# A change to a kernel

A Trainium2 kernel in Tile. Each change is traced through the code before it is run; then its result is given, and at the end why.

## The inputs

From the reference program:

~~~python
kernel_name = 'mk_flamingo_gated_d4_seqx_r8_c6f1cf'
~~~

The reference program's inputs, by name, type and shape:

~~~text
x: float32 [4, 256, 128]
ctx_1024: float32 [4, 256, 128]
mask_BxSxS2_bk0: bool [4, 256, 256]
g_xattn: float32 [4]
g_ffn: float32 [4]
L0_xattn_Wq: float32 [128, 128]
L0_xattn_Wk: float32 [128, 128]
L0_xattn_Wv: float32 [128, 128]
L0_xattn_Wo: float32 [128, 128]
L0_ffn_W_Q: float32 [128, 128]
L0_ffn_W_K: float32 [128, 128]
L0_ffn_W_O: float32 [128, 128]
L0_ffn_W_inv: float32 [128, 128]
L0_ffn_V_fwd: float32 [8, 128, 64]
L0_ffn_W_fwd: float32 [8, 128, 64]
L0_ffn_U_fwd: float32 [8, 128, 64]
L0_ffn_b_fwd: float32 [8, 128]
L0_ffn_V_inv: float32 [8, 128, 64]
L0_ffn_W_inv_exp: float32 [8, 128, 64]
L0_ffn_U_inv: float32 [8, 128, 64]
L0_ffn_b_inv: float32 [8, 128]
L0_ffn_router_w1: float32 [128, 128]
L0_ffn_router_b1: float32 [128]
L0_ffn_router_w2: float32 [8, 128]
L0_ffn_router_b2: float32 [8]
L0_ffn_alpha_bi: float32 []
L0_ffn_expert_bias: float32 [8]
L1_xattn_Wq: float32 [1024, 128]
L1_xattn_Wkv: float32 [2048, 128]
L1_xattn_Wo: float32 [128, 1024]
L1_xattn_nbias: float32 [1]
L1_ffn_centroids: float32 [8, 128]
L1_ffn_gamma: float32 [8, 128]
L1_ffn_beta: float32 [8, 128]
L1_ffn_W1: float32 [8, 512, 128]
L1_ffn_b1: float32 [8, 512]
L1_ffn_W2: float32 [8, 128, 512]
L1_ffn_b2: float32 [8, 128]
L2_ffn_kernel: float32 [128, 128]
L2_ffn_bias: float32 [128]
L2_ffn_a: float32 [128, 16]
L2_ffn_b: float32 [16, 128]
L3_xattn_ln_l_w: float32 [128]
L3_xattn_ln_l_b: float32 [128]
L3_xattn_ln_c_w: float32 [128]
L3_xattn_ln_c_b: float32 [128]
L3_xattn_Wq: float32 [128, 1024]
L3_xattn_Wkv: float32 [128, 2048]
L3_xattn_Wo: float32 [1024, 128]
L3_xattn_bo: float32 [128]
L3_ffn_gate_w: float32 [8, 128]
L3_ffn_gate_k: float32 [8, 128, 512]
L3_ffn_up_k: float32 [8, 128, 512]
L3_ffn_down_k: float32 [8, 512, 128]
L3_ffn_sh_gate: float32 [128, 256]
L3_ffn_sh_up: float32 [128, 256]
L3_ffn_sh_down: float32 [256, 128]
~~~

## The kernel

This version passes the check below. Parts that the changes do not touch are left out, as marked.

~~~python
import math
from contextlib import ExitStack
import numpy as np
import concourse.bass as bass
import concourse.tile as tile
from concourse import bass_isa, mybir
from concourse._compat import with_exitstack
from concourse.masks import make_identity
F32 = mybir.dt.float32
U8 = mybir.dt.uint8
I32 = mybir.dt.int32
AF = mybir.ActivationFunctionType
# ... lines 13 to 18 left out
GT = G * T
GN = G * S
H = 16
E = 8
EPS = 1e-5
SCALE8 = 1.0 / math.sqrt(8.0)
FEATS, PAIRS, VALUES = 20, 7, 5
BLOCK = P
# ... lines 27 to 41 stand in the diff
        return [ps_mm([P, 512], f"{name}_{i}") for i in range(2)]
    def feat(name):
        return work.tile([P, GN], F32, tag="feat", name=name, bufs=FEATS)
    def feat2(name):
        return feat(name).rearrange("p (c q) -> p c q", c=2)
    def pair(shape, name):
# ... lines 48 to 57 stand in the diff
                nc.vector.tensor_scalar(dst, src, scale, None, ALU.mult)
        elif scale is None:
# ... lines 60 to 65 stand in the diff
        nc.sync.dma_start(out=x[b], in_=a["x"][b].rearrange("(t p) d -> p t d", p=P))
    def load_ctx(b):
        nc.scalar.dma_start(out=ctxT[:, b * S : (b + 1) * S], in_=a["ctxT"][:, b * S : (b + 1) * S])
    def load(name, shape, src, tag=None):
        t = wts.tile(shape, F32, tag=tag or name, name=name, bufs=1)
        nc.sync.dma_start(out=t, in_=src)
        return t
    def expert_weights(name, width, src):
        t = wts.tile([P, E, 1024], F32, tag="wexp", name=name, bufs=1)
        for e in range(E):
            nc.sync.dma_start(out=t[:, e, 0:width], in_=src[e])
        return t
    wide0 = wts.tile([P, 16, 512], F32, tag="wexp", name="wide0", bufs=1)
    def load_wide(i, src, down=False, queue=nc.sync):
        t = wide0[:, i, :]
        if down:
            t = t.rearrange("p (c d) -> p c d", c=4)
            src = src.rearrange("(c p) d -> p c d", p=P)
        queue.dma_start(out=t, in_=src)
# ... lines 85 to 87 left out
    wk0 = load_wide(1, a["L0x_WkT"], queue=nc.scalar).rearrange("d (c m) -> d c m", c=4)
# ... lines 89 to 91 left out
    early = wts.tile([P, 7, D], F32, tag="small", name="early", bufs=1)
# ... lines 93 to 99 left out
    gates = const.tile([P, 8], F32, name="gates")
    nc.scalar.dma_start(out=gates[:, 0:4], in_=a["g_xattn"].partition_broadcast(P))
    nc.scalar.dma_start(out=gates[:, 4:8], in_=a["g_ffn"].partition_broadcast(P))
    f0 = {n: load_early(2 + i, n) for i, n in enumerate(("L0f_WQT", "L0f_WKT", "L0f_WinvT", "L0f_WOT", "L0f_w1T"))}
    f0v, f0w, f0u, f0b = [], [], [], []
    for br, (v, w, u, bb) in enumerate(
        (("L0f_V_fwd", "L0f_W_fwd", "L0f_U_fwd", "L0f_b_fwd"), ("L0f_W_inv_exp", "L0f_V_inv", "L0f_U_inv", "L0f_b_inv"))
    ):
        f0v.append(load_wide(2 + 3 * br, a[v]))
        f0w.append(load_wide(3 + 3 * br, a[w]))
        f0u.append(load_wide(4 + 3 * br, a[u], down=True))
        f0b.append(load(bb, [E, D], a[bb]))
# ... lines 112 to 116 left out
    ctx_tm = load("ctx_tm", [P, B, T, D], a["ctx"].rearrange("b (t p) d -> p b t d", p=P))
    maskT = wts.tile([P, B, T, S], U8, name="maskT")
# ... lines 119 to 127 left out
    wb2 = wts.tile([17, D], F32, name="wb2")
# ... lines 129 to 131 left out
    lnlb = load("lnlb", [P, 1], a["L3x_ln_l_b"])
    lncw = load("lncw", [P, 1], a["L3x_ln_c_w"])
    lncb = load("lncb", [P, 1], a["L3x_ln_c_b"])
# ... lines 135 to 141 stand in the diff
        out=tri, in_=tri, pattern=[[1, S]], compare_op=ALU.is_ge, fill=0.0, base=0, channel_multiplier=-1
    )
    neghalf = const.tile([P, T], F32, name="neghalf")
    nc.gpsimd.memset(neghalf, -0.5)
    ones = const.tile([1, P], F32, name="ones")
# ... lines 147 to 150 left out
    ones8 = const.tile([P, 1], F32, name="ones8")
    nc.vector.tensor_tensor(row8, row8, ident.rearrange("p (j e) -> p j e", j=4), ALU.mult)
    nc.vector.tensor_reduce(ones8, row8.rearrange("p j e -> p (j e)"), AX.X, ALU.add)
    nmx = []
    for i in range(2):
        nmx.append([const.tile([P, T, 4, 32], F32, name=f"nmx{i}_{k}") for k in range(2)])
        for t in nmx[i]:
            nc.gpsimd.memset(t, 0.0)
    def values8(name):
        return work.tile([P, T, H, 32], F32, tag="va", name=f"va_{name}", bufs=VALUES)
# ... lines 161 to 163 left out
    idx8 = const.tile([P, GT, E], F32, name="idx8")
    pick = const.tile([P, 4, 32], F32, name="pick")
    below = const.tile([P, E, E], F32, name="below")
    nth = const.tile([1, 16, E], F32, name="nth")
    spare = const.tile([1, 8], F32, name="spare")
    zero = const.tile([P, D], F32, name="zero")
    nval = const.tile([P, T], F32, name="nval")
    tg = const.tile([P, 8], F32, name="tg")
    gn0 = const.tile([P, T], F32, name="gn0")
    rbias0 = const.tile([P, E], F32, name="rbias0")
    def small_constants():
        nc.gpsimd.iota(idx8, pattern=[[0, GT], [1, E]], base=-E, channel_multiplier=0, allow_small_or_imprecise_dtypes=True)
        nc.gpsimd.memset(pick, 0.0)
        for i in range(4):
            nc.gpsimd.memset(pick[:, i, i : i + 1], 1.0)
        nc.gpsimd.memset(pick[:, 0, 4:32], 1.0)
        nc.gpsimd.memset(below, float(BLOCK))
        nc.gpsimd.affine_select(
            out=below, in_=below, pattern=[[1, E], [-1, E]], compare_op=ALU.is_gt, fill=0.0, base=0, channel_multiplier=0
        )
        nc.gpsimd.iota(nth, pattern=[[1, 16], [0, E]], base=0, channel_multiplier=0, allow_small_or_imprecise_dtypes=True)
        nc.gpsimd.memset(zero, 0.0)
        nc.gpsimd.iota(nval, pattern=[[P, T]], base=1, channel_multiplier=1, allow_small_or_imprecise_dtypes=True)
        nc.scalar.activation(tg, gates, AF.Tanh)
        rn = const.tile([P, T], F32, name="rn")
        nc.vector.reciprocal(rn, nval)
# ... lines 190 to 213 stand in the diff
        st = small.tile([P, n, 6], F32, tag="bnst", name=f"st_{name}")
        mv = small.tile([P, n, 2], F32, tag="bnmv", name=f"mv_{name}")
        for t in range(n):
            nc.vector.bn_stats(st[:, t, :], src[:, t, :])
        for t in range(n):
            nc.vector.bn_aggr(mv[:, t, :], st[:, t, :])
        ve = small.tile([P, n], F32, tag="bnve", name=f"ve_{name}")
        nc.gpsimd.tensor_scalar(ve, mv[:, :, 1], EPS, None, ALU.add)
        rs = small.tile([P, n], F32, tag="bnrs", name=f"rs_{name}")
        nc.gpsimd.tensor_tensor(rs, ve, neghalf, ALU.pow)
        yield 3.0
        for t in range(n):
            o, i = dst(t), src[:, t, :]
            if len(o.shape) > 2:
                i = i.rearrange("p (c j e) -> p c j e", c=4, j=4)
            nc.vector.tensor_scalar(o, i, mv[:, t, 0:1], rs[:, t : t + 1], ALU.subtract, ALU.mult)
        yield HOP
    def normed(src, name, tag="ln"):
        o = work.tile([P, T, D], F32, tag=tag, name=name, bufs={"fe": 4, "ne": 3}.get(tag, 2))
        yield from layernorm(src, lambda t: o[:, t, :], name)
        return o
    def transposed(dst, src, name):
        pt = ps_mm([P, S], f"pt_{name}")
        for t in range(T):
            nc.tensor.transpose(pt[:, t * P : (t + 1) * P], src[:, t, :], ident)
        evac(dst, pt)
        yield HOP
    def project(w, src, name):
        pp = ps_mm([P, GN], f"pp_{name}")
        nc.tensor.matmul(pp, lhsT=w, rhs=src, start=True, stop=True)
# ... lines 244 to 246 left out
    def attention8(b, start, finish, layer):
        rows = [slice(32 * j, 32 * j + 32) for j in range(4)]
        class Batch:
            def __init__(self, b):
                self.b, self.name = b, f"a{layer}_{b}"
                self.qp, self.kp, self.va, steps = start(b)
                self.begun = Stream(steps)
                self.oT, self.qm = {}, {}
                self.nmx = nmx.pop()
            def scores(self, c):
                self.sc = [ps_mm([P, T, S], f"sc_{self.name}_{c}_{j}") for j in range(4)]
                for qt in range(T):
                    for j, r in enumerate(rows):
# ... lines 260 to 266 left out
            def maxima(self, c):
                for j in range(4):
                    nc.vector.tensor_reduce(self.nmx[c % 2][:, :, j, 8], self.sc[j], AX.X, ALU.max, negate=True)
            def less_max(self, c):
                pm = ps_mm([P, S], f"pm_{self.name}_{c}")
                for t in range(T):
                    nc.tensor.transpose(
                        pm[:, t * P : (t + 1) * P], self.nmx[c % 2][:, t].rearrange("p j e -> p (j e)"), ident
# ... lines 275 to 278 left out
            def weights(self, c):
                st = [ps_mm([P, T, S], f"st_{self.name}_{c}_{j}") for j in range(4)]
                for kt in range(T):
                    for j, r in enumerate(rows):
# ... lines 283 to 290 left out
                for n in range(2):
                    pw = pair([P, 2, T, S], f"pw_{self.name}_{c}_{n}")
                    for i in range(2):
                        nc.scalar.activation(pw[:, i], st[2 * n + i], AF.Exp, scale=SCALE8)
                    out.append(pw)
                return out
            def values(self, c, pw):
                po = ps_mm([P, S], f"po_{self.name}_{c}")
                for kt in range(T):
                    for j, r in enumerate(rows):
                        nc.tensor.matmul(
                            po[r, :],
                            lhsT=self.va[:, kt, 4 * c + j, :],
                            rhs=pw[j // 2][:, j % 2, kt, :],
                            start=(kt == 0),
                            stop=(kt == T - 1),
                        )
                if c % 2 == 0:
                    self.oT[c // 2] = feat2(f"oTp_{self.name}_{c}")
                nc.scalar.copy(self.oT[c // 2][:, c % 2, :], po)
            def finished(self):
                yield HOP
                o = tokens(f"o_{self.name}").rearrange("p (t h e) -> p t h e", t=T, h=H)
                rs = small.tile([P, T, H], F32, tag="rs", name=f"rs_{self.name}")
                for t in range(T):
                    pf = ps_mm([P, H, 32], f"pfo_{self.name}_{t}")
                    for c in range(4):
                        nc.tensor.transpose(
                            pf[:, 4 * c : 4 * c + 4, :].rearrange("p h e -> p (h e)"),
                            self.oT[c // 2][:, c % 2, t * P : (t + 1) * P],
                            ident,
                        )
                    nc.vector.reciprocal(rs[:, t, :], pf[:, :, 8])
                    nc.vector.tensor_tensor(
                        o[:, t], pf[:, :, 0:8], rs[:, t, :].unsqueeze(2).to_broadcast([P, H, 8]), ALU.mult
# ... lines 326 to 333 stand in the diff
        a.maxima(0)
        yield 2.0
        for c in range(4):
# ... lines 337 to 341 left out
            if behind:
                a.values(*behind)
            behind = (c, a.weights(c))
            yield 1.8
        nmx.append(a.nmx)
        yield 1.0
        a.values(*behind)
        yield from a.finished()
    class Heads64:
        def __init__(self, b):
            self.b = b
            self.prs, self.oT, self.qh, self.kh, self.va = {}, {}, {}, {}, {}
            self.projected = False
        def wide(self, w, src, cp, name, scale=None):
            pp = ps_mm([P, 2, S], f"pw_{name}_{self.name}_{cp}")
            for ci in range(2):
                c = 2 * cp + ci
                nc.tensor.matmul(pp[:, ci, :], lhsT=w[:, c * P : (c + 1) * P], rhs=src, start=True, stop=True)
# ... lines 360 to 365 left out
        def project_values(self, n):
            va = self.va[n] = work.tile([P, T, 8, 64], F32, tag="va", name=f"va_{self.name}_{n}", bufs=VALUES)
# ... lines 368 to 390 left out
        def values(self, cp):
            po = ps_mm([P, 2, S], f"po_{self.name}_{cp}")
            for ci in range(2):
                for kt in range(T):
                    for jj in range(2):
                        nc.tensor.matmul(
                            po[64 * jj : 64 * jj + 64, ci, :],
                            lhsT=self.va[cp // 2][:, kt, 4 * (cp % 2) + 2 * ci + jj, :],
                            rhs=self.prs[2 * cp + ci][:, jj, kt * S : (kt + 1) * S],
                            start=(kt == 0),
                            stop=(kt == T - 1),
                        )
            self.oT[cp] = feat2(f"oT_{self.name}_{cp}")
            nc.scalar.copy(self.oT[cp], po)
# ... lines 405 to 424 left out
        def divide(self):
            nc.vector.reciprocal(self.rs, self.rs)
            yield 2.2
            if self.b % G == G - 1:
                for cp in range(4):
                    pb = ps_mm([P, 2, S], f"pb_{self.name}_{cp}")
                    for ci in range(2):
                        for jj in range(2):
                            k = 64 * ci + 32 * jj + cp
                            nc.tensor.matmul(
                                pb[64 * jj : 64 * jj + 64, ci, :],
                                lhsT=ident[:, k : k + 1].to_broadcast([P, 64]),
# ... lines 437 to 443 left out
            rw = dram.tile([64, 2, S], F32, tag="rw", name=f"rw_{self.name}", bufs=4)
# ... lines 445 to 459 left out
        def output(self):
            pf = ps_mm([P, T, D], f"pf_{self.name}")
            for t in range(T):
                if self.bias is not None:
                    nc.tensor.matmul(pf[:, t, :], lhsT=ones, rhs=self.bias, start=True, stop=False)
                for c in range(8):
                    nc.tensor.matmul(
                        pf[:, t, :],
                        lhsT=self.oT[c // 2][:, c % 2, t * P : (t + 1) * P],
                        rhs=self.wo[:, c, :],
                        start=(c == 0 and self.bias is None),
# ... lines 471 to 474 left out
    def attention64(batches, start, done, after):
        hs = [Heads64(b) for b in batches]
        begun, ends = {}, []
        for h, before in zip(hs, [None] + hs):
            h.before = before
        steps = [(h, cp) for h in hs for cp in range(4)]
        def at(n):
            return steps[n] if 0 <= n < len(steps) else None
        def begin(h):
            yield from joined(after[h.b])
            yield from start(h)
        def ended(h):
            yield HOP
            yield from h.divide()
            yield from h.output()
            yield HOP
            yield from done(h.b)
        for n in range(-2, len(steps)):
            if n == -2 or (n % 4 == 0 and n // 4 + 1 < len(hs)):
                h = hs[0 if n == -2 else n // 4 + 1]
                begun[h] = Stream(begin(h))
            two, one, this = at(n + 2), at(n + 1), at(n)
            if two and two[1] == 0:
                yield from joined(begun[two[0]])
            if one:
                one[0].scores(2 * one[1])
# ... lines 501 to 504 left out
            if this:
                this[0].values(this[1])
# ... lines 507 to 509 left out
                if this[1] == 3:
                    ends.append(Stream(ended(this[0])))
            if one:
                one[0].scores(2 * one[1] + 1)
                yield 0.9
            if one and one[1] % 2 == 0:
                one[0].project_values(one[1] // 2)
                yield 1.7
            if two and two[1] == 3:
# ... lines 519 to 526 stand in the diff
        nc.vector.tensor_tensor(o, o, idx8, ALU.mult)
        yield 0.5
        first = small.tile([P, GT], F32, tag="first", name=f"first_{name}")
        nc.vector.tensor_reduce(first, o, AX.X, ALU.min)
        nc.vector.tensor_tensor(o, idx8, first.unsqueeze(2).to_broadcast([P, GT, E]), ALU.is_equal)
        return o
    def softmax8(lg, n, name):
        m = small.tile([P, n], F32, tag="smm", name=f"smm_{name}")
        nc.vector.tensor_reduce(m, lg, AX.X, ALU.max)
        nc.vector.tensor_tensor(lg, lg, m.unsqueeze(2).to_broadcast([P, n, E]), ALU.subtract)
        nc.scalar.activation(lg, lg, AF.Exp)
        yield 1.0
        s = small.tile([P, n], F32, tag="sms", name=f"sms_{name}")
        nc.vector.tensor_reduce(s, lg, AX.X, ALU.add)
        nc.vector.reciprocal(s, s)
        nc.vector.tensor_tensor(lg, lg, s.unsqueeze(2).to_broadcast([P, n, E]), ALU.mult)
    def blocks(k):
# ... lines 544 to 549 stand in the diff
                zeroed = nc.sync.dma_start(
                    out=t.rearrange("(j p) d -> p j d", p=P), in_=zero.unsqueeze(1).to_broadcast([P, blocks(k), D])
                )
                slots_of[f"f{layer}_{g}"] = t, zeroed
                yield 3.0
    class Routed:
        def __init__(self, g, name):
            self.name, self.g = name, g
# ... lines 558 to 563 stand in the diff
            hot = hots[0]
            if len(hots) == 2:
                hot = small.tile([P, GT, E], F32, tag="hot12", name=f"hot_{name}", bufs=2)
# ... lines 567 to 577 left out
            yield HOP
            cum = small.tile([P, GT + 1, E], F32, tag="cum", name=f"cum_{name}", bufs=2)
# ... lines 580 to 583 left out
            blk = small.tile([P, E], F32, tag="blk", name=f"blk_{name}", bufs=2)
# ... lines 585 to 588 left out
            bb = small.tile([P, E, E], F32, tag="bb", name=f"bb_{name}", bufs=2)
            nc.vector.tensor_tensor(bb, below, blk.unsqueeze(1).to_broadcast([P, E, E]), ALU.mult)
            first = small.tile([P, E], F32, tag="first8", name=f"first_{name}", bufs=2)
            nc.vector.tensor_reduce(first, bb, AX.X, ALU.add)
            nc.vector.scalar_tensor_tensor(blk, blk, float(BLOCK), first, ALU.mult, ALU.add)
            yield 0.6
            base = small.tile([P, GT, E], F32, tag="base", name=f"base_{name}", bufs=2)
            nc.vector.scalar_tensor_tensor(base, pc[:, 0], -1.0, cum[:, 0:GT, :], ALU.add, ALU.add)
            nc.vector.tensor_tensor(base, base, first.unsqueeze(1).to_broadcast([P, GT, E]), ALU.add)
            self.slots, self.writes, self.moves, self.zeroed = [], [], [], zeroed
            for i, h in enumerate(hots):
                at = small.tile([P, GT, E], F32, tag="at", name=f"at_{name}_{i}", bufs=2)
                nc.vector.tensor_tensor(at, base, h, ALU.mult)
                sf = small.tile([P, GT], F32, tag="sf", name=f"sf_{name}_{i}", bufs=2)
                nc.vector.tensor_reduce(sf, at, AX.X, ALU.add)
                si = small.tile([P, GT], I32, tag="si", name=f"si_{name}_{i}", bufs=4)
                nc.vector.tensor_copy(si, sf)
                self.slots.append(si)
                self.moves += [(i, t, src) for t in range(GT)]
                yield 0.7
            ef = small.tile([1, 16, E], F32, tag="ef", name=f"ef_{name}", bufs=2)
# ... lines 610 to 612 left out
            es = small.tile([1, 16], F32, tag="es", name=f"es_{name}", bufs=2)
            nc.vector.tensor_reduce(es, ef, AX.X, ALU.add)
            self.experts = small.tile([1, 16], I32, tag="ei", name=f"ei_{name}", bufs=2)
            nc.vector.tensor_scalar(self.experts, es, float(E - 1), None, ALU.min)
            yield from joined(*after)
            yield from self.dispatch()
        def dispatch(self):
            for i, t, src in self.moves:
                write = nc.gpsimd.indirect_dma_start(
                    slots_of[self.name][0],
                    bass.IndirectOffsetOnAxis(ap=self.slots[i][:, t : t + 1], axis=0),
                    src(t),
                    None,
                )
                for w in self.writes:
                    tc.declare_no_dep(write.ins, w.ins, reason="slots differ")
                self.need(write, self.zeroed)
                self.writes.append(write)
                nc.gpsimd.memset(spare, 0.0)
                yield 1.3
        def need(self, later, earlier):
            tc.add_manual_dep(
                later.ins,
                earlier.ins.name,
                mybir.DependencyInfo(mybir.DependencyClass.Sync, mybir.DependencyReason.DATA),
                reason="slots",
            )
        def fetch(self, j):
            k = min(self.n, j + 4)
            t = self.xs[j // 4] = feat(f"xs_{self.name}_{j}").rearrange("p (j d) -> p j d", j=4)
            read = nc.sync.dma_start(out=t[:, 0 : k - j, :], in_=self.rv[:, j:k, :])
            for w in self.writes:
                self.need(read, w)
# ... lines 646 to 653 left out
        def run(self, width, weights, down_weights, turn, up, cost):
# ... lines 655 to 667 left out
            def before(j):
                e = self.expert(j, [mybir.EngineType.DVE])
                st = pair([P, width], f"st_{name}_{j}")
                nc.vector.tensor_copy(st, weights[:, bass.ds(e, 1), 0:width].rearrange("p o n -> p (o n)"))
                pt = ps_mm([P, P], f"pt_{name}_{j}")
                nc.tensor.transpose(pt, self.xs[j // 4][:, j % 4, :], ident)
                xT = work.tile([P, P], F32, tag="xT", name=f"xT_{name}_{j}", bufs=3)
# ... lines 675 to 691 left out
            ready, behind = [before(0)], None
            yield 1.0
            ready.append(before(1))
            yield 1.0
            for j in range(n):
                st, xT = ready.pop(0)
# ... lines 698 to 702 left out
                if j + 2 < n:
                    ready.append(before(j + 2))
                yield cost
# ... lines 706 to 708 left out
            for i, si in enumerate(self.slots):
                y = feat(f"yg_{name}_{i}").rearrange("p (t d) -> p t d", t=GT)
                for t in range(GT):
                    nc.gpsimd.indirect_dma_start(
                        y[:, t, :], None, back, bass.IndirectOffsetOnAxis(ap=si[:, t : t + 1], axis=0)
                    )
                self.out.append(y)
            yield 8.0
    def start0(b):
# ... lines 718 to 731 left out
        def values():
            pv = ps_mm([P, T, H, 8], f"pv0_{b}")
            for t in range(T):
                nc.tensor.matmul(
                    pv[:, t].rearrange("p h e -> p (h e)"),
                    lhsT=cb[:, t * P : (t + 1) * P],
                    rhs=wv0,
                    start=True,
                    stop=True,
                )
            evac(va[:, :, :, 0:8], pv)
        def steps():
# ... lines 744 to 749 left out
            values()
            yield 0.4
            keys(1)
            yield 0.9
            queries(1)
# ... lines 755 to 760 stand in the diff
        for t in range(T):
            nc.tensor.matmul(pf[:, t, :], lhsT=oT[:, t * P : (t + 1) * P], rhs=wo0, start=True, stop=True)
        nc.vector.scalar_tensor_tensor(x[b], pf, tg[:, 0:1], x[b], ALU.mult, ALU.add)
        yield 1.2
    def feed0(b):
        room = [wide0[:, 8 + 2 * b + i, :].rearrange("p (c q) -> p c q", c=2) for i in range(2)]
# ... lines 767 to 775 left out
        for i, w in enumerate(("L0f_WQT", "L0f_WKT")):
# ... lines 777 to 784 left out
        hT = room[0]
# ... lines 786 to 788 left out
        nc.scalar.activation(hT, ph, AF.Gelu, bias=b1c0)
# ... lines 790 to 796 left out
        yield HOP
        lg = small.tile([P, 2 * T, E], F32, tag="lg", name=f"f0w_{b}")
# ... lines 799 to 806 left out
        for br in range(2):
            for t in range(T):
                nc.tensor.matmul(
                    pw[:, br, t * P : (t + 1) * P], lhsT=lg[:, br * T + t, :], rhs=ident, start=True, stop=True
                )
        evac(wT, pw)
        yield HOP
        wd = dram.tile([E, 2, S], F32, tag="wd", name=f"f0wd_{b}", bufs=4)
# ... lines 815 to 825 left out
        def products(n, wb):
# ... lines 827 to 832 left out
            pr = room[n % 2]
# ... lines 834 to 884 left out
        a.weigh, a.eps, a.wq, a.wkv, a.wo, a.bias, a.gate = sparse, 1e-32, wq1, wkv1, wo1, None, tg[:, 1:2]
# ... lines 886 to 907 left out
    def route1(g):
# ... lines 909 to 918 left out
        al = small.tile([P, GT], F32, tag="al", name=f"f1al_{g}")
        nc.scalar.activation(al, m, AF.Sigmoid)
        pw = ps_mm([E, GN], f"f1pw_{g}")
        for t in range(GT):
            nc.tensor.matmul(pw[:, t * P : (t + 1) * P], lhsT=hot[:, t, :], rhs=ident, start=True, stop=True)
# ... lines 924 to 929 left out
        acc = work.tile([P, GT, D], F32, tag="acc", name=f"f1acc_{g}")
# ... lines 931 to 934 left out
    def feed1(g):
# ... lines 936 to 950 left out
        yield from r.run(518, shared["we1"], a["L1f_down"], turn, up, 1.9)
# ... lines 952 to 958 left out
    wq2 = const.tile([P, D], F32, name="wq2")
    def quantised():
        wmax = const.tile([P, 1], F32, name="wmax")
        nc.vector.tensor_reduce(wmax, wk2, AX.X, ALU.max, apply_absolute_value=True)
        yield HOP
        wall = const.tile([P, 1], F32, name="wall")
        nc.gpsimd.partition_all_reduce(wall, wmax, P, bass_isa.ReduceOp.max)
        yield HOP
        wscale = const.tile([P, 1], F32, name="wscale")
        nc.vector.tensor_scalar(wscale, wall, 1.0 / 7.0, None, ALU.mult)
        rscale = const.tile([P, 1], F32, name="rscale")
        nc.vector.reciprocal(rscale, wscale)
        nc.vector.tensor_scalar(wq2, wk2, rscale, ROUND, ALU.mult, ALU.add)
        nc.vector.tensor_scalar(wq2, wq2, ROUND, 7.0, ALU.subtract, ALU.min)
        nc.vector.tensor_scalar(wq2, wq2, -8.0, wscale, ALU.max, ALU.mult)
    def start2(b):
# ... lines 975 to 979 left out
        def queries(n):
            pt = ps_mm([P, 2, S], f"pq2_{b}_{n}")
            for ci in range(2):
                for t in range(T):
                    nc.tensor.transpose(
                        pt[:, ci, t * P : (t + 1) * P], xpad[:, t, 2 * n + ci].rearrange("p j e -> p (j e)"), ident
                    )
            nc.scalar.copy(qp[n], pt)
        def values():
            nc.gpsimd.tensor_copy(va[:, :, :, 0:8], ctx_tm[:, b].rearrange("p t (h e) -> p t h e", e=8))
        def steps():
# ... lines 991 to 996 left out
            values()
# ... lines 998 to 1000 left out
            yield 0.6
            keys(1)
# ... lines 1003 to 1008 stand in the diff
        yield from transposed(xT, xn, f"x2_{b}")
        pz = ps_mm([16, S], f"pz_{b}")
        nc.tensor.matmul(pz, lhsT=wa2, rhs=xT, start=True, stop=True)
        z = work.tile([17, S], F32, tag="z", name=f"z_{b}", bufs=1)
# ... lines 1013 to 1022 left out
    def clipped_exp(sc, name):
        pr = pair([P, 2, 512], f"pr_{name}")
        for jj in range(2):
            nc.scalar.activation(pr[:, jj, :], sc[jj], AF.Exp)
        nc.vector.tensor_scalar(pr, pr, math.exp(11.0), math.exp(-11.0), ALU.min, ALU.max)
        return pr
    def affine_transposed(src, w, bias, name, tag):
        pt = ps_mm([P, S], f"pt_{name}")
        for t in range(T):
            nc.tensor.transpose(pt[:, t * P : (t + 1) * P], src[:, t, :], ident)
        o = work.tile([P, S], F32, tag=tag, name=name)
        nc.vector.tensor_scalar(o, pt, w, bias, ALU.mult, ALU.add)
        yield HOP
        return o
    def start3(h):
# ... lines 1038 to 1043 stand in the diff
        yield from places_free(h)
        h.qT = yield from affine_transposed(xl, lnlw, lnlb, f"lT3_{b}", "qT")
        cn = yield from normed(ctx_tm[:, b], f"c3_{b}")
        h.srcT = yield from affine_transposed(cn, lncw, lncb, f"cT3_{b}", "cT")
    def prepare3(b):
# ... lines 1049 to 1057 left out
        yield HOP
        sc = small.tile([P, T, E], F32, tag="lgb", name=f"f3s_{b}")
# ... lines 1060 to 1063 left out
    def shared3(g):
        xT = xTs[g]
        hs, pps = [feat(f"f3hs_{g}_{f}") for f in range(2)], []
        for f in range(2):
            fs = slice(f * P, (f + 1) * P)
            pp = ps_pair(f"pp_f3sh_{g}_{f}")
            nc.tensor.matmul(pp[0], lhsT=shared["shg"][:, fs], rhs=xT, start=True, stop=True)
            yield 0.9
            nc.tensor.matmul(pp[1], lhsT=shared["shu"][:, fs], rhs=xT, start=True, stop=True)
            yield 0.9
            gated(hs[f], pp, f"f3sh_{g}_{f}")
        yield HOP
        py = ps_mm([P, GT, D], f"py_f3s_{g}")
        for t in range(GT):
            for f in range(2):
                nc.tensor.matmul(
                    py[:, t, :], lhsT=hs[f][:, t * P : (t + 1) * P], rhs=shared["shd"][:, f, :], start=(f == 0), stop=(f == 1)
                )
            yield 0.5
        accs[g] = work.tile([P, GT, D], F32, tag="acc", name=f"f3acc_{g}")
        nc.scalar.copy(accs[g], py)
    def gated(dst, pp, name):
        sl = feat(f"sl_{name}")
        nc.scalar.activation(sl, pp[0], AF.Silu)
# ... lines 1088 to 1093 stand in the diff
        for i in range(G):
            nc.vector.tensor_copy(sc[:, i * T : (i + 1) * T, :], scs[i])
        m = small.tile([P, GT], F32, tag="top", name=f"f3m_{g}")
        nc.vector.tensor_reduce(m, sc, AX.X, ALU.max)
        hot1 = yield from first_is_max(sc, m, f"f3a_{g}")
        rest = small.tile([P, GT, E], F32, tag="rest", name=f"f3r_{g}")
        nc.vector.scalar_tensor_tensor(rest, hot1, -2.0, sc, ALU.mult, ALU.add)
        yield 0.9
        m2 = small.tile([P, GT], F32, tag="top", name=f"f3m2_{g}")
        nc.vector.tensor_reduce(m2, rest, AX.X, ALU.max)
        hot2 = yield from first_is_max(rest, m2, f"f3b_{g}")
        yield 0.6
        r = Routed(g, f"f3_{g}")
        groups3[g] = (r, (m, m2), beside)
# ... lines 1108 to 1113 stand in the diff
        acc = accs[g]
        def turn(xT, st, pt):
            nc.vector.tensor_copy(xT, pt)
# ... lines 1117 to 1130 left out
        yield from r.run(1024, shared["we3"], a["L3f_down"], turn, up, 2.8)
# ... lines 1132 to 1137 left out
        for i in range(G):
# ... lines 1139 to 1142 left out
            yield HOP
            nc.scalar.dma_start(out=out[b].rearrange("(t p) d -> p t d", p=P), in_=x[b])
    shared = {}
# ... lines 1146 to 1149 left out
    def weights1():
        yield from joined(*begun0.values())
        shared["we1"] = expert_weights("we1", 518, a["L1f_experts"])
        late = wts.tile([P, 7, D], F32, tag="small", name="late", bufs=1)
        shared["shg"] = late[:, 0:2, :].rearrange("p c d -> p (c d)")
        shared["shu"] = late[:, 2:4, :].rearrange("p c d -> p (c d)")
        shared["shd"] = late[:, 4:6, :]
        nc.sync.dma_start(out=shared["shg"], in_=a["L3f_sh_gate"])
        nc.sync.dma_start(out=shared["shu"], in_=a["L3f_sh_up"])
        nc.sync.dma_start(out=shared["shd"], in_=a["L3f_sh_down"].rearrange("(c p) d -> p c d", p=P))
    def chain(g):
        batches = [G * g + i for i in range(G)]
# ... lines 1162 to 1174 stand in the diff
            shared["we3"] = expert_weights("we3", 1024, a["L3f_experts"])
        second = {b: Stream(attention8(b, start2, finish2, 2), BETWEEN * i) for i, b in enumerate(batches)}
        yield from attention64(batches, start3, prepare3, second)
        yield from route3(g)
        yield from feed3(g)
    ET = mybir.EngineType
# ... lines 1181 to 1190 stand in the diff
        o = np.zeros((D, H, 32), w.dtype)
        o[:, :, 0:8] = w.T.reshape(D, H, 8)
        return o.reshape(D, H * 32)
# ... lines 1194 to 1208 left out
    o = {
        "x": n["x"],
        "ctx": n["ctx_1024"],
# ... lines 1212 to 1265 left out
    return {k: np.ascontiguousarray(v) for k, v in o.items()}
def kernel(**inputs):
    import concourse.bacc as _bacc
    from concourse.bass_utils import run_bass_kernel_spmd as _run
    nc = _bacc.Bacc("TRN2", target_bir_lowering=False, num_devices=1)
    arrays, args = {}, {}
    for name, v in _laid_out(inputs).items():
        arrays[f"in_{name}_dram"] = v
        args[name] = nc.dram_tensor(f"in_{name}_dram", v.shape, mybir.dt.from_np(v.dtype), kind="ExternalInput").ap()
    out = nc.dram_tensor("out_0_dram", (B, S, D), F32, kind="ExternalOutput").ap()
# ... lines 1276 to 1279 left out
~~~

## The check

Each version is built for the chip and then run in the instruction-level simulator with its race detector on. The run must end, and the outputs must be finite and agree with the reference within bounds. A version can fail by a data race, a semaphore race, a deadlock, NaN or inf, wrong values, a read of memory that it has not written, or a refusal by the build. The simulator fills memory that was never written with NaN and refuses most reads of bytes that still belong to an earlier tile. Tile gives a tile its slot at its first write; tiles of one tag take their slots in the order in which the code first writes them, while other ready work may be reordered; a deadlock over slots is found when the kernel is built. The race detector takes semaphore waits and drains, with what follows from them, as order. Queue order serves between TensorE's matmuls and transposes, except in the row-tile case below; on another engine it does not order a compute instruction's write after an earlier compute instruction's read, whatever the distance. It also counts as data races, when nothing orders them, two engines on one PSUM bank and 32-partition quadrant, reads included; two matmuls from different row tiles of one tiling mode into one bank and quadrant; and two Pool instructions in which different Q7 cores both read or both write the same 16 partitions, the cores being counted from each operand's start partition. A wait on an engine's compute instruction covers its earlier compute instructions. Most reads of SBUF or PSUM bytes last written under another tensor's name are refused, padding included.

## Change 1, to the kernel above

~~~diff
--- before.py
+++ after.py
@@ -27,15 +27,251 @@
 LATER = 28.0
 BETWEEN = 16.0
 ROUND = 12582912.0
+LEAD = 0.1
+class Plan:
+    ENGINES = {"tensor": "PE", "vector": "DVE", "scalar": "ACT", "gpsimd": "POOL", "sync": "SP"}
+    TABLES = {"Exp": "exp", "Tanh": "exp", "Silu": "silu", "Gelu": "gelu", "Sigmoid": "sigmoid"}
+    HOP = 0.2
+    def __init__(self):
+        self.known, self.steps, self.uses = False, {}, {}
+        self.begin()
+    def begin(self):
+        self.names, self.left = {}, dict(self.uses)
+        self.free = dict.fromkeys(self.ENGINES.values(), 0.0)
+        self.written, self.read, self.room, self.tiling, self.table, self.dma = {}, {}, {}, None, None, 0.0
+        self.place, self.either, self.stream = {}, False, None
+        self.now = 0.0
+        self.streams = []
+    def allocated(self, tag, bufs, name, real):
+        if self.stream:
+            self.stream.made += 1
+            name = (name, self.stream.made) + self.stream.name
+        else:
+            name = (name,)
+        self.names[real] = name
+        if not self.known:
+            assert name not in self.place, name
+            self.place[name] = tag
+            if self.stream:
+                self.stream.step.append(("room", tag, bufs, name))
+        self.take(self, tag, bufs, name)
+    def take(self, state, tag, bufs, name):
+        held = self.room.setdefault(tag, [])
+        gone = [h for h in held if self.known and not self.left.get(h)]
+        when = 0.0
+        if len(held) >= bufs and gone:
+            h = min(gone, key=lambda h: max(self.written.get(h, 0.0), self.read.get(h, 0.0)))
+            when = max(self.written.get(h, 0.0), self.read.get(h, 0.0))
+            held.remove(h)
+        held.append(name)
+        self.read[name] = when
+    def issued(self, queue, op, args, kwargs):
+        aps, whole = [], [("", v) for v in args] + list(kwargs.items())
+        for k, v in whole:
+            if isinstance(v, bass.IndirectOffsetOnAxis):
+                v = v.ap
+            if isinstance(v, bass.AP):
+                aps.append((k, v))
+        dst = next((v for k, v in aps if k == "out"), None)
+        if dst is None:
+            dst = aps[0][1]
+        ins = [v for k, v in aps if v is not dst]
+        key = lambda v: self.key(v)
+        note = (self.engine(queue), self.cost(queue, op, dst, ins, kwargs, args), [k for k in map(key, ins) if k], key(dst))
+        for k in note[2] + [note[3]]:
+            if k and not self.known:
+                self.uses[k[0]] = self.uses.get(k[0], 0) + 1
+            elif k:
+                self.left[k[0]] = self.left.get(k[0], 0) - 1
+        if not self.known and self.stream:
+            self.stream.step.append(note)
+        if self.known or not self.stream:
+            self.apply(note, self.free, self.written, self.read, self)
+    def key(self, ap):
+        name = self.names.get(ap.name)
+        if name is None:
+            return None
+        return (name, ap.offset // 512 % 16 if name == ("wide0",) else 0)
+    def engine(self, queue):
+        return "EITHER" if self.either and not self.known else queue
+    def cost(self, queue, op, dst, ins, kwargs, args):
+        n = lambda v: math.prod(v.shape[1:])
+        if op.endswith("dma_start"):
+            return ("dma", math.prod(dst.shape) * 4e-3, 1.0 if queue == "POOL" else 0.45)
+        if queue == "PE":
+            one = op == "transpose"
+            w, mv = (ins[0], ins[1]) if one else (kwargs["lhsT"], kwargs["rhs"])
+            k, m = w.shape[0], n(w)
+            tiling = (k if k in (32, 64) else 128, m if m in (32, 64) else 128)
+            if one:
+                tiling = (128, 128)
+            took = (1 if one else 2) * max(n(mv) * 0.84e-3, 0.111) * tiling[0] * tiling[1] / 128.0**2
+            return ("pe", took, tiling)
+        size = max([n(dst)] + [n(v) for v in ins if v.shape[0] == dst.shape[0]])
+        deep = any(v.space == bass.MemoryType.PSUM for v in ins)
+        if queue == "ACT":
+            f = [v for v in list(args) + list(kwargs.values()) if isinstance(v, AF)]
+            return ("act", 0.12 + size * 0.80e-3, self.TABLES.get(f[0].name) if f else None)
+        if queue == "POOL":
+            return ("at", 0.1 + size * (0.85e-3 if op == "memset" else 1.0e-3 if len(ins) < 2 else 2.0e-3))
+        if op == "reciprocal":
+            return ("at", 0.1 + size * 6.5e-3)
+        return ("at", 0.12 + size * (1.0e-3 if deep or len(ins) > 1 else 0.58e-3))
+    def apply(self, note, free, written, read, flags):
+        e, cost, ins, dst = note
+        ready = max([0.0] + [written.get(k, 0.0) for k in ins])
+        if dst:
+            ready = max(ready, read.get(dst, read.get(dst[0], 0.0)))
+        if e == "EITHER":
+            e = self.sooner(ready, free)
+        begin = max(free[e], ready)
+        end = begin
+        if cost[0] == "dma":
+            end = begin + cost[2]
+            flags.dma = max(flags.dma, end) + cost[1] / 200.0
+            free[e], done = end, flags.dma + 1.8
+        else:
+            end = begin + cost[1]
+            if cost[0] == "pe":
+                end += 0.094 * (flags.tiling not in (None, cost[2]))
+                flags.tiling = cost[2]
+            elif cost[0] == "act" and cost[2]:
+                end += 1.28 * (flags.table != cost[2])
+                flags.table = cost[2]
+            free[e], done = end, end + self.HOP
+        for k in ins:
+            read[k] = max(read.get(k, 0.0), done)
+            read[k[0]] = max(read.get(k[0], 0.0), done)
+        if dst:
+            written[dst] = max(written.get(dst, 0.0), done)
+            written[dst[0]] = max(written.get(dst[0], 0.0), done)
+        return begin
+    def sooner(self, ready, free):
+        return "DVE" if max(free["DVE"], ready) + 0.1 < max(free["ACT"], ready) else "ACT"
+    def evacuates(self, dst, src):
+        if not self.known:
+            return "ACT"
+        k = self.key(src)
+        return self.sooner(self.written.get(k, 0.0) if k else 0.0, self.free)
+    def standing(self, stream):
+        step = self.steps.get((stream.name, stream.n))
+        if not step:
+            return 0.0
+        free, written, read = dict(self.free), _Over(self.written), _Over(self.read)
+        flags = _Flags(self.tiling, self.table, self.dma)
+        t, want, stood = self.free["PE"], {}, 0.0
+        for note in step:
+            if note[0] == "room":
+                tag, bufs, name = note[1:]
+                held = self.room.get(tag, [])
+                want[tag] = want.get(tag, 0) + 1
+                gone = sorted(
+                    max(self.written.get(h, 0.0), self.read.get(h, 0.0)) for h in held if not self.left.get(h)
+                )
+                spare = bufs - len(held)
+                if want[tag] > spare + len(gone):
+                    return None
+                read[name] = gone[want[tag] - spare - 1] if want[tag] > spare else 0.0
+        for note in step:
+            if note[0] == "room":
+                continue
+            e = note[0]
+            before = dict(free) if e == "EITHER" else None
+            begin = self.apply(note, free, written, read, flags)
+            if e == "EITHER":
+                e = next(k for k in ("DVE", "ACT") if before[k] != free[k])
+            if e == "PE":
+                stood += max(0.0, begin - max(t, self.free["PE"]))
+                t = max(free["PE"], t)
+                self_free = None
+            else:
+                since = max(self.free[e], t + 0.4)
+                if begin > since:
+                    stood += {"SP": 0.3, "POOL": 0.3}.get(e, 0.6) * (begin - since)
+                    self_free = None
+        return stood
+    def run(self):
+        while self.streams:
+            able = [s for s in self.streams if s.wait is None or s.wait()]
+            assert able, "all streams wait"
+            if self.known:
+                rated = [(v + LEAD * s.at, i, s) for i, s in enumerate(able) for v in [self.standing(s)] if v is not None]
+                s = min(rated)[2] if rated else min(able, key=lambda s: s.at)
+            else:
+                s = min(able, key=lambda s: s.at)
+            if s.wait is not None:
+                s.at, s.wait = max(s.at, self.now), None
+            self.now, self.stream, s.step = max(self.now, s.at) if not self.known else s.at, s, []
+            cost = next(s.steps, None)
+            if not self.known:
+                self.steps[s.name, s.n] = s.step
+            s.n += 1
+            self.stream = None
+            if cost is None:
+                s.done = True
+                self.streams.remove(s)
+            elif callable(cost):
+                s.wait = cost
+            else:
+                s.at += cost
+class _Flags:
+    def __init__(self, tiling, table, dma):
+        self.tiling, self.table, self.dma = tiling, table, dma
+class _Over(dict):
+    def __init__(self, under):
+        self.under = under
+    def get(self, k, default=None):
+        return self[k] if k in self else self.under.get(k, default)
+class _Told:
+    def __init__(self, plan, engine, name):
+        self.plan, self.engine, self.name = plan, engine, name
+    def __getattr__(self, op):
+        f = getattr(self.engine, op)
+        def call(*args, **kwargs):
+            r = f(*args, **kwargs)
+            self.plan.issued(self.name, op, args, kwargs)
+            return r
+        return call
+class _Core:
+    def __init__(self, plan, nc):
+        self.nc = nc
+        for k, v in plan.ENGINES.items():
+            setattr(self, k, _Told(plan, getattr(nc, k), v))
+    def __getattr__(self, k):
+        return getattr(self.nc, k)
+class _Pool:
+    def __init__(self, plan, pool, name, bufs):
+        self.plan, self.pool, self.name, self.bufs = plan, pool, name, bufs
+    def tile(self, shape, dtype, name, tag=None, bufs=None):
+        kw = {k: v for k, v in (("tag", tag), ("bufs", bufs)) if v is not None}
+        t = self.pool.tile(shape, dtype, name=name, **kw)
+        self.plan.allocated((self.name, tag or name), bufs or self.bufs, name, t.name)
+        return t
+def flamingo_kernel(tc: tile.TileContext, a: dict, out: bass.AP):
+    import concourse.bacc as bacc
+    class Known(Exception):
+        pass
+    plan = Plan()
+    nc = bacc.Bacc("TRN2", target_bir_lowering=False, num_devices=1)
+    b = {k: nc.dram_tensor(f"in_{k}_dram", v.shape, v.dtype, kind="ExternalInput").ap() for k, v in a.items()}
+    o = nc.dram_tensor("out_0_dram", out.shape, out.dtype, kind="ExternalOutput").ap()
+    try:
+        with tile.TileContext(nc) as first:
+            _body(first, b, o, plan, Known)
+    except Known:
+        pass
+    plan.known = True
+    plan.begin()
+    _body(tc, a, out, plan, None)
 @with_exitstack
-def flamingo_kernel(ctx: ExitStack, tc: tile.TileContext, a: dict, out: bass.AP):
-    nc = tc.nc
-    const = ctx.enter_context(tc.tile_pool(name="const", bufs=1))
-    wts = ctx.enter_context(tc.tile_pool(name="wts", bufs=1))
-    work = ctx.enter_context(tc.tile_pool(name="work", bufs=2))
-    small = ctx.enter_context(tc.tile_pool(name="small", bufs=4))
-    dram = ctx.enter_context(tc.tile_pool(name="dram", bufs=2, space=bass.MemoryType.DRAM))
-    psum = ctx.enter_context(tc.tile_pool(name="psum", bufs=2, space=bass.MemoryType.PSUM))
+def _body(ctx: ExitStack, tc: tile.TileContext, a: dict, out: bass.AP, plan: Plan, known):
+    nc = _Core(plan, tc.nc)
+    const = _Pool(plan, ctx.enter_context(tc.tile_pool(name="const", bufs=1)), "const", 1)
+    wts = _Pool(plan, ctx.enter_context(tc.tile_pool(name="wts", bufs=1)), "wts", 1)
+    work = _Pool(plan, ctx.enter_context(tc.tile_pool(name="work", bufs=2)), "work", 2)
+    small = _Pool(plan, ctx.enter_context(tc.tile_pool(name="small", bufs=4)), "small", 4)
+    dram = _Pool(plan, ctx.enter_context(tc.tile_pool(name="dram", bufs=2, space=bass.MemoryType.DRAM)), "dram", 2)
+    psum = _Pool(plan, ctx.enter_context(tc.tile_pool(name="psum", bufs=2, space=bass.MemoryType.PSUM)), "psum", 2)
     def ps_mm(shape, name):
         return psum.tile(shape, F32, tag="mm", name=name, bufs=8)
     def ps_pair(name):
@@ -48,10 +284,9 @@
         return work.tile(shape, F32, tag="pr", name=name, bufs=PAIRS)
     def tokens(name):
         return work.tile([P, S], F32, tag="s1k", name=name, bufs=3)
-    copies = [0]
     def evac(dst, src, scale=None):
-        copies[0] += 1
-        if copies[0] % 3 == 0:
+        plan.either = True
+        if plan.evacuates(dst, src) == "DVE":
             if scale is None:
                 nc.vector.tensor_copy(dst, src)
             else:
@@ -60,6 +295,7 @@
             nc.scalar.copy(dst, src)
         else:
             nc.scalar.mul(dst, src, scale)
+        plan.either = False
     x = [const.tile([P, T, D], F32, tag=f"x{b}", name=f"x{b}") for b in range(B)]
     ctxT = wts.tile([P, B * S], F32, tag="ctxT", name="ctxT", bufs=1)
     def load_x(b):
@@ -135,7 +371,7 @@
     bo3 = load("bo3", [1, D], a["L3x_bo"])
     gwT = load("gwT", [P, E], a["L3f_gate_wT"])
     ident = const.tile([P, P], F32, name="ident")
-    make_identity(nc, ident)
+    make_identity(tc.nc, ident)
     tri = const.tile([P, S], F32, name="tri")
     nc.gpsimd.memset(tri, 1.0)
     nc.gpsimd.affine_select(
@@ -190,24 +426,18 @@
         yield 3.0
         nc.vector.tensor_scalar(gn0, rn, tg[:, 4:5], None, ALU.mult)
         nc.vector.tensor_tensor(rbias0, rb0, eb0, ALU.add)
-    streams, now = [], [0.0]
     class Stream:
         def __init__(self, steps, later=0.0):
-            self.steps, self.at, self.done = steps, now[0] + later, False
-            streams.append(self)
-    def run_streams():
-        while streams:
-            s = min(streams, key=lambda s: s.at)
-            now[0] = s.at
-            cost = next(s.steps, None)
-            if cost is None:
-                s.done = True
-                streams.remove(s)
-            else:
-                s.at += cost
+            self.steps, self.done, self.wait, self.n, self.children, self.made, self.step = steps, False, None, 0, 0, 0, []
+            self.at = (plan.stream.at if plan.stream else 0.0) + later
+            parent = plan.stream or roots
+            self.name = parent.name + (parent.children,)
+            parent.children += 1
+            plan.streams.append(self)
+    class roots:
+        name, children = (), 0
     def joined(*others):
-        while not all(s.done for s in others):
-            yield 0.5
+        yield lambda: all(s.done for s in others)
     HOP = 1.2
     def layernorm(src, dst, name):
         n = src.shape[1]
@@ -326,8 +556,7 @@
                     )
                 yield 1.3
                 yield from finish(self.b, o.rearrange("p t h e -> p t (h e)"))
-        while not nmx:
-            yield 0.5
+        yield lambda: bool(nmx)
         a, behind = Batch(b), None
         yield from joined(a.begun)
         a.scores(0)
@@ -519,8 +748,7 @@
                 two[0].projected = True
         yield from joined(*ends)
     def places_free(h):
-        while h.before and not h.before.projected:
-            yield 0.5
+        yield lambda: not h.before or h.before.projected
     def first_is_max(s, m, name):
         o = small.tile([P, GT, E], F32, tag="hot", name=f"hot_{name}")
         nc.vector.tensor_tensor(o, s, m.unsqueeze(2).to_broadcast([P, GT, E]), ALU.is_equal)
@@ -544,6 +772,7 @@
         return (k * GN + E * (BLOCK - 1)) // BLOCK
     slots_of = {}
     def empty_slots():
+        yield from joined(shared["small"])
         for layer, k in ((1, 1), (3, 2)):
             for g in range(B // G):
                 t = dram.tile([blocks(k) * BLOCK, D], F32, tag=f"rows{layer}", name=f"rows_f{layer}_{g}")
@@ -558,6 +787,7 @@
         def assign(self, hots, src, after=()):
             name = self.name
             n = self.n = blocks(len(hots))
+            yield from joined(shared["slots"])
             rows, zeroed = slots_of[name]
             self.rv = rows.rearrange("(j p) d -> p j d", p=P)
             self.xs = {}
@@ -755,6 +985,7 @@
             yield 0.9
         return qp, kp, va, steps()
     def finish0(b, o):
+        yield from joined(shared["small"])
         oT = tokens(f"oT0_{b}")
         yield from transposed(oT, o, f"o0_{b}")
         pf = ps_mm([P, T, D], f"pf0_{b}")
@@ -1003,6 +1234,7 @@
             yield 0.6
         return qp, kp, va, steps()
     def finish2(b, o):
+        yield from joined(shared["quantised"])
         nc.vector.scalar_tensor_tensor(x[b], o, tg[:, 2:3], x[b], ALU.mult, ALU.add)
         xn = yield from normed(x[b], f"x2f_{b}")
         xT = tokens(f"xT2_{b}")
@@ -1038,6 +1270,7 @@
         b = h.b
         h.name = f"a3_{b}"
         h.weigh, h.eps, h.bias, h.gate = clipped_exp, None, bo3, tg[:, 3:4]
+        yield lambda: "wo" in shared
         h.wq, h.wkv, h.wo = shared["wq"], shared["wkv"], shared["wo"]
         xl = yield from normed(x[b], f"x3a_{b}")
         yield from layernorm(xl, lambda t: xl[:, t, :], f"x3l_{b}")
@@ -1088,6 +1321,7 @@
         nc.vector.tensor_tensor(dst, pp[1], sl, ALU.mult)
     accs = {}
     def route3(g):
+        yield lambda: "shd" in shared
         beside = Stream(shared3(g))
         xs, scs = zip(*(normed3[G * g + i] for i in range(G)))
         sc = small.tile([P, GT, E], F32, tag="lg", name=f"f3s_{g}")
@@ -1108,6 +1342,7 @@
         yield from r.assign([hot1, hot2], lambda t: xs[t // T][:, t % T, :])
     def feed3(g):
         r, weight, beside = groups3[g]
+        yield lambda: "we3" in shared
         r.fetch(0)
         yield from joined(beside)
         yield 2.5
@@ -1162,13 +1397,13 @@
         first = {b: Stream(beginning(b), BETWEEN * i) for i, b in enumerate(batches)}
         begun0.update(first)
         if g == 1:
-            shared["loads"] = Stream(weights1())
+            Stream(weights1())
         yield from attention64(batches, start1, prepare1, first)
         if g == 1:
             shared["wq"] = load("wq3", [P, 1024], a["L3x_Wq"], tag="xwq")
             shared["wkv"] = load("wkv3", [P, 2048], a["L3x_Wkv"], tag="xwkv")
             shared["wo"] = load("wo3", [P, 8, D], a["L3x_Wo"].rearrange("(c p) d -> p c d", p=P), tag="xwo")
-        yield from joined(shared["loads"])
+        yield lambda: "we1" in shared
         yield from route1(g)
         yield from feed1(g)
         if g == 1:
@@ -1181,10 +1416,12 @@
     with tc.manual_schedule(engines={ET.PE, ET.DVE, ET.Activation, ET.Pool, ET.SP}):
         for g in range(B // G):
             Stream(chain(g), LATER * g)
-        Stream(small_constants(), 11.0)
-        Stream(empty_slots(), 20.0)
-        Stream(quantised(), 60.0)
-        run_streams()
+        shared["small"] = Stream(small_constants(), 11.0)
+        shared["slots"] = Stream(empty_slots(), 20.0)
+        shared["quantised"] = Stream(quantised(), 60.0)
+        plan.run()
+    if known:
+        raise known
 def _laid_out(i):
     n = {k: np.asarray(v) for k, v in i.items()}
     def heads(w):
~~~

### Trace

1. The diff, hunk by hunk.
- Hunk 1 adds `Plan` and the proxies `_Told`, `_Core`, `_Pool`. `flamingo_kernel` now runs `_body` twice: on a scratch `Bacc`, then on the real context.
- `evac` asks the plan whether ACT or DVE copies. `make_identity` gets `tc.nc`.
- `Stream` gains names and waits; `joined` yields one callable.
- `nmx` and `places_free` polls become callables.
- New joins: `empty_slots` and `finish0` on "small", `assign` on "slots", `finish2` on "quantised".
- New waits on `"wo"`, `"shd"`, `"we3"`, `"we1"`; `shared["loads"]` goes. The last hunk names three streams, calls `plan.run()` and raises `known`.
- No shape, tag or buffer count changes: "mm" 8, "feat" 20, "pr" 7, "va" 5.

2. Does the first pass leak into the real build? `_body(first, b, o, plan, Known)` uses its own `nc`; `if known: raise known` leaves through the context and meets `except Known`. Then `plan.known = True; plan.begin()` clears names, streams and times and copies `uses` into `left`. The second body gets `None`, so nothing is raised. How the context leaves on an exception is not printed. The written path is consistent.

3. Do the two passes name the same steps? A stream is `parent.name + (parent.children,)`: roots give (0,), (1,) and so on, up to quantised. `roots` is a fresh class per body. A tile is `(name, made) + stream.name`, and `made` counts within one stream. The old `joined` yielded a timing-dependent number of times; the new one yields exactly once, as do the other waits. Thus `(name, n)` means the same code in both passes. Closed.

4. Does `issued` take every instruction? For `matmul(pp, lhsT=w, rhs=src, ...)` the list is pp, w, src; no "out", so dst is pp, and the PE cost reads `kwargs["lhsT"]`. For transpose, `ins` is in and identity. `memset(t, 0.0)` leaves one AP as dst. Both indirect forms end in "dma_start" and unwrap `v.ap`. The `offset // 512` expression runs only for wide0. This needs a tile to be a `bass.AP`, which its direct use of `rearrange` and slicing suits. Calls in omitted lines, such as those in `expert`, cannot be checked.

5. Does an evac become illegal? Both choices already stood there: DVE `tensor_copy` or `tensor_scalar`, ACT `copy` or `mul`. Sources such as `pt` and `pv` are PSUM fp32, which the Trainium skill lets both engines read. Tile draws the dependencies from the chosen instruction. In pass 1 the note says "EITHER", and `apply` resolves it with `sooner`.

6. Can a reader be traced before its constant's writer, now that the order is free? `pick`, `below`, `nth`, `tg`, `zero` and `idx8` come from `small_constants`. `finish0` opens with `joined(shared["small"])`, so its `tg[:, 0:1]` is written first; the later printed uses follow it. `empty_slots` joins small before reading `zero`, and `assign` joins slots before `slots_of[name]`. The streams are stored in `shared` before `plan.run()`, so the lookups succeed. Closed for printed uses.

7. `wq2` is filled by `quantised`, but the join is in `finish2`, while a reader may be in `start2`; those lines are omitted. Can start2 overtake? The rating is `standing + 0.1 * at`. Quantised begins at 60, rating 6 plus stall, with three short steps and two yields of HOP 1.2. Chain 0 reaches layer 2 only after two attentions and two feeds, with `at` carried forward by every cost and every wait. Streams at a larger `at` rate worse by 0.1 each unit, and `wk2` was loaded at the start. Quantised finishing first is strongly favoured, though no printed join enforces it.

8. Weights in shared slots: could chain 1 load `we3` while chain 0 still reads `we1`? Line 1174 `if g == 1:` runs straight into the load, with no join on chain 0. The step records `("room", ("wts", "wexp"), 1, name)`. Held is [we1]; its `left` stays positive while feed1(0) has reads of it to trace, so spare is 0, gone is empty, and `want[tag] > spare + len(gone)` returns None. The step is not rated while any other able step is. The same serves xwq, xwkv, xwo. For `we1` over wide0, `joined(*begun0.values())` adds a real wait, and chain 1 has put both groups into `begun0` before creating that stream.

9. The fallback: if every able stream returns None, `min(able, key=at)` goes on and `take` appends beyond bufs, which could leave a slot cycle. Is this near? In attention8 the first four score banks are reduced by `maxima(0)` in the step that writes them, so "mm" banks are mostly freed inside a step. Tiles held over steps include feat, pr and va; their owners go on by consuming them. A stall of all streams would need partial holders on every path; no count rules it out.

10. Waits: `yield lambda: bool(nmx)` is tested when `able` is formed, and the chosen stream then runs `Batch(b)` at once, popping. Two waiters cannot take one entry. With two entries, later batches wait until `nmx.append(a.nmx)`. `"wo"` is set after wq and wkv in the same step; `"shd"` and `"we1"` come from weights1; `"we3"` from chain 1. Chain 0 waits on chain 1 there, but chain 1's printed waits do not depend on chain 0's layer 3. `all streams wait` is not reached.

11. Added order hazards: `_Told` returns the instruction, so `need` and `declare_no_dep` still get write, read and zeroed. Tile tracks every other operand in the new code order, the reused `nmx` tiles included.

12. Weighing. No certain fault follows. The riskiest access is the `we3` load over `we1`, closed by the None in `standing`; the remaining doubts are a slot deadlock through the fallback and the late quantised join. The forecast is a pass, with deadlock as the leading alternative.

Verdict before the run: it passes the check (chance of passing: 69 in 100).

### Result

The version passed the check.

## Why change 1 passed

A near version read memory that it had not written, or went out of bounds:

~~~text
RuntimeError: Attempt to read data for sbuf tensor zero_185 (id: 53) accessed memory that's uninitialized
~~~

From that version to this one:

~~~diff
--- before.py
+++ after.py
@@ -773,4 +773,5 @@
     slots_of = {}
     def empty_slots():
+        yield from joined(shared["small"])
         for layer, k in ((1, 1), (3, 2)):
             for g in range(B // G):
@@ -787,4 +788,5 @@
             name = self.name
             n = self.n = blocks(len(hots))
+            yield from joined(shared["slots"])
             rows, zeroed = slots_of[name]
             self.rv = rows.rearrange("(j p) d -> p j d", p=P)
@@ -984,4 +986,5 @@
         return qp, kp, va, steps()
     def finish0(b, o):
+        yield from joined(shared["small"])
         oT = tokens(f"oT0_{b}")
         yield from transposed(oT, o, f"o0_{b}")
@@ -1232,4 +1235,5 @@
         return qp, kp, va, steps()
     def finish2(b, o):
+        yield from joined(shared["quantised"])
         nc.vector.scalar_tensor_tensor(x[b], o, tg[:, 2:3], x[b], ALU.mult, ALU.add)
         xn = yield from normed(x[b], f"x2f_{b}")
@@ -1413,7 +1417,7 @@
         for g in range(B // G):
             Stream(chain(g), LATER * g)
-        Stream(small_constants(), 11.0)
-        Stream(empty_slots(), 20.0)
-        Stream(quantised(), 60.0)
+        shared["small"] = Stream(small_constants(), 11.0)
+        shared["slots"] = Stream(empty_slots(), 20.0)
+        shared["quantised"] = Stream(quantised(), 60.0)
         plan.run()
     if known:
~~~

The change lets `Plan.run` pick streams by `standing` plus `LEAD * s.at`, so a stream's start time no longer fixes when its code is traced. Constants written inside `small_constants`, such as `zero` by `nc.gpsimd.memset(zero, 0.0)`, could then be traced after their readers. Tile draws dependencies from the order in which the code writes the instructions; a read traced before its write gets no wait on it.

In this version `empty_slots` opens with `yield from joined(shared["small"])`, so the DMA reading `zero.unsqueeze(1)` is traced only once `small_constants` is done. `assign` joins "slots" before `slots_of[name]`, `finish0` joins "small" before `tg[:, 0:1]`, and `finish2` joins "quantised".

The near version lacks exactly these joins and the three stored handles. Its message names `zero_185` as uninitialized; the read is likely the zeroing DMA in `empty_slots`, the only printed reader of `zero`. In the kernel before the change, the smallest `at` ran first, with starts 11.0, 20.0 and 60.0 keeping writer ahead of reader. The deciding rule, that a read of memory never written is refused, comes from the check and the message; the trace-order cause comes from the code.

On a chip. No chip run of this version is shown, and a pass in the simulator leaves that open.

The trace in hindsight. Step 6 decided it: it named `zero`, its writer and the join that orders the reader. Step 3's "`joined` yields exactly once" holds in the code. Step 7 says "no printed join enforces it" for a possible `wq2` reader in `start2`; the only reader of `wq2` is in left-out lines of `finish2`, and the printed join in `finish2` covers it. The pass shows that this build met no unwritten `wq2`. Step 9's doubt over the fallback beyond `bufs` is settled for this build: no slot deadlock arose. Whether the fallback was ever taken is not shown. Steps 4 and 7 rested on left-out lines, step 2 on how the context leaves on an exception. Step 8 is false in one clause: chain 1 does not put "both groups into `begun0`", since its `begun0.update(first)` adds only its own batches and chain 0's come from chain 0's own call.

To carry over. When a change replaces time-ordered tracing of generator streams with a scored choice, check for every constant filled in one stream that each reader in another joins it before its first read.
